# A change to a kernel

A Trainium2 kernel in raw Bass. Each change is traced through the code before it is run; then its result is given, and at the end why.

## The inputs

From the reference program:

~~~python
kernel_name = 'mk_macaron_d1_jaxref_r8_e076c8'
~~~

The reference program's inputs, by name, type and shape:

~~~text
L0_attn_hidden_states: float32 [8, 256, 256]
L0_attn_Wq: float32 [256, 192]
L0_attn_Wk: float32 [256, 192]
L0_attn_Wv: float32 [256, 384]
L0_attn_Wa: float32 [256, 6]
L0_attn_Wb: float32 [256, 6]
L0_attn_Wg: float32 [256, 384]
L0_attn_Wo: float32 [384, 256]
L0_attn_conv_wq: float32 [192, 4]
L0_attn_conv_wk: float32 [192, 4]
L0_attn_conv_wv: float32 [384, 4]
L0_attn_A_log: float32 [6]
L0_attn_dt_bias: float32 [6]
L0_attn_norm_weight: float32 [64]
L0_ffn_gate_w: float32 [8, 256]
L0_ffn_w1: float32 [8, 256, 176]
L0_ffn_w2: float32 [8, 176, 256]
L0_ffn_w3: float32 [8, 256, 176]
L0_ffn_sw1: float32 [256, 176]
L0_ffn_sw2: float32 [176, 256]
L0_ffn_sw3: float32 [256, 176]
~~~

## The kernel

This version passes the check below. Parts that the changes do not touch are left out, as marked.

~~~python
from contextlib import ExitStack
import concourse.bass as bass
from concourse import mybir
ALU = mybir.AluOpType
ACT = mybir.ActivationFunctionType
AX_X = mybir.AxisListType.X
F32 = mybir.dt.float32
F32R = mybir.dt.float32r
BF16 = mybir.dt.bfloat16
I32 = mybir.dt.int32
P = 128
B, T, D = 8, 256, 256
CH = 32
NQ = P // CH
NG = B // NQ
NC = T // CH
NT = NG * NC
KD = D // P
NP = NT // 2
TOK = NT * P
E, HID = 8, 176
NE = E + 1
UP = 2 * HID
HH = HID // 2
CHUNK = 512
NCHUNK = TOK // CHUNK
TPC = CHUNK // P
H, DK, DV = 6, 32, 64
QK, VD = H * DK, H * DV
FEAT = 2 * QK + VD
FM = FEAT // P
GAB = VD + 2 * H
KO = VD // P
INST = NT * H
# ... lines 35 to 37 left out
TAPS = 4
PAD = TAPS - 1
# ... lines 40 to 42 left out
GTOK = NC * P
# ... lines 44 to 47 left out
XR, YR, GR = 4, 4, 8
XS = 3
# ... lines 50 to 56 left out
LAST = [EXJ[g * GX + GX - 1] for g in range(NG)]
# ... lines 58 to 64 stand in the diff
    return (total - r + ring - 1) // ring
def shared_at(n):
    return [i for kind, i in JOBS if kind == "sh"].index(n) + 1
C_ID, C_TRI, C_STR, C_BLK = 0, P, 2 * P, 3 * P
# ... lines 69 to 77 left out
C_ALL = C_SLOT + GX + 1
# ... lines 79 to 98 left out
def macaron(nc, x, wq, wk, wv, wg, wa, wb, wo, cwq, cwk, cwv, a_log, dt_bias, nw, gate_w,
            w1, w2, w3, sw1, sw2, sw3, consts, out):
    ctx = ExitStack()
    base = (nc.sbuf_base + 63) // 64 * 64
    room = nc.sbuf_usable_end - base
    def at(name, off, shape, dt=F32):
        n = 4
        for s in shape[1:]:
            n *= s
        assert off + n <= room, (name, off + n, room)
        return nc.alloc_sbuf_tensor_at(name, shape, dt, offset=base + off)
# ... lines 110 to 118 stand in the diff
    o = 48 * KB
    ident = at("ident", o, [P, C_ALL])
# ... lines 121 to 123 left out
    moments = at("moments", o, [P, NT, 2])
    o += 4 * NT * 2
    vareps = at("vareps", o, [P, NT])
    o += 4 * NT
    stdev = at("stdev", o, [P, NT])
    o += 4 * NT
    rstd = at("rstd", o, [P, NT])
# ... lines 131 to 133 left out
    cw = at("cw", o, [P, FM, TAPS])
# ... lines 135 to 140 left out
    gh = at("gh", o + 4 * KD * E, [P, KD, E], F32R)
    gl = at("gl", o + 8 * KD * E, [P, KD, E], F32R)
    o += 12 * KD * E
    XN = (o + 63) // 64 * 64
    xn = at("xn", XN, [P, NT, D])
# ... lines 146 to 156 left out
    ffn = []
    for f in range(2):
# ... lines 159 to 166 left out
        for name, shape, dt in (("xin", [P, XR, D], F32), ("xh", [P, XS, KD, P], F32R), ("xl", [P, XS, KD, P], F32R),
# ... lines 168 to 186 left out
                n *= d
# ... lines 188 to 196 stand in the diff
    wqkv_r = at("wqkv_r", FEND, [P, KD, FEAT])
# ... lines 198 to 202 left out
    silug = at("silug", o, [P, NT, VD])
    o += 4 * NT * VD
    qkv = at("qkv", o, [P, NT, FEAT])
# ... lines 206 to 209 left out
    BR = o
    wqkvh = at("wqkvh", o, [P, KD, FEAT], F32R)
    wqkvl = at("wqkvl", o + 4 * KD * FEAT, [P, KD, FEAT], F32R)
    o += 8 * KD * FEAT
# ... lines 214 to 224 stand in the diff
    assert 12 * KD * FEAT >= SL and 2 * SL <= 8 * KD * (FEAT + GAB) + 4 * B * (PAD + T)
    dec = at("dec", BR, [P, INST, CH])
    kT = at("kT", BR + SL, [P, NT, QK])
    qgT = at("qgT", BR + 2 * SL, [P, NT, QK])
    kb = at("kb", YS, [P, NT // 2, QK])
    tt = at("tt", BR + 3 * SL, [P, INST, CH])
    assert o >= BR + 4 * SL
    ab = at("ab", o, [P, NT, 2 * H])
    o += 4 * NT * 2 * H
# ... lines 234 to 242 stand in the diff
    SB = 4 * NG * VD
    dlt, tmpS, tmpR = (at(n, TL + i * SB, [P, NG, VD]) for i, n in enumerate(["dlt", "tmpS", "tmpR"]))
# ... lines 245 to 250 left out
    R = at("R", XN, [P, NG, VD])
# ... lines 252 to 259 stand in the diff
    X = at("X", 16 * KB, [P, IH, CH, CH])
    U = at("U", 16 * KB + SL, [P, IH, CH, CH])
    S = at("S", 42 * KB, [P, 2, NG, VD])
    ps = ctx.enter_context(nc.psum_tensor("ps", [P, 8, 512], F32))
# ... lines 264 to 266 left out
    inv_in = nc.dram_tensor("inv_in", [NQ, INST, CH, CH], F32, kind="Internal").ap()
    names = (
# ... lines 269 to 277 stand in the diff
        "r_ok R_ok d_ok dlt_ok o_ok o_ev su_ok S_ok "
# ... lines 279 to 290 stand in the diff
            return s["y_ok"], NX * f + of_kind("ex", q)
        return s["sh_ok"], NT * f + of_kind("sh", q)
    @block.sync
    def _(sp):
        def load_up(f, e0, e1, sm):
            t = ffn[f]
            for k in range(KD):
                r = slice(k * P, (k + 1) * P)
                for w, sw, c in ((w1, sw1, slice(0, HID)), (w3, sw3, slice(HID, UP))):
                    if e0 == E:
                        sp.dma_start(t["r13"][:, E, k, c], sw[r, :]).then_inc(s[sm], 16)
                    else:
                        sp.dma_start(t["r13"][:, e0:e1, k, c],
                                     w[e0:e1, r, :].rearrange("e p h -> p e h")).then_inc(s[sm], 16)
        def load_shared_down(f, sm):
            for k in range(2):
                sp.dma_start(ffn[f]["r2"][:, E, k, :], sw2[k * HH:(k + 1) * HH, :]).then_inc(s[sm], 16)
        def load_down(f):
# ... lines 309 to 318 stand in the diff
            for i in range(GX * D // ZW):
                sp.dma_start(rows[:, i * ZW:(i + 1) * ZW], zero[:, :]).then_inc(s[f"zeroed{g}"], 16)
        def sorted_tiles(f):
# ... lines 322 to 336 left out
            for i in range(NX + 6):
                if i < NX:
# ... lines 339 to 357 stand in the diff
            sp.dma_start(wqkv_r[:, k, 0:QK], wq[r, :]).then_inc(s["rattn"], 16)
            sp.dma_start(wqkv_r[:, k, QK:2 * QK], wk[r, :]).then_inc(s["rattn"], 16)
# ... lines 360 to 390 left out
        sp.dma_start(inv_in.rearrange("q (n h) s t -> (q n) (h s t)", h=IH),
# ... lines 392 to 404 stand in the diff
        sp.wait_ge(s["o_ok"], NC)
# ... lines 406 to 417 stand in the diff
    def _(pe):
        def layernorm(ph, g):
            if ph == 0 and g == 0:
                pe.wait_ge(s["const_in"], 16)
            for n in range(g * NC, (g + 1) * NC):
                m = n // 2
                pe.wait_ge(s[("xn_even", "xn_odd")[n % 2]], NP * ph + m + 1)
                if n % 2 == 0 and m >= 4:
                    pe.wait_ge(s["xlo_ok"], NP * ph + m - 3)
                src = n % 4 if ph == 1 else n
                for k in range(KD):
                    mm = pe.transpose(ps[:, m % 4, k * 2 * P + (n % 2) * P:k * 2 * P + (n % 2) * P + P],
                                      xn[:, src, k * P:(k + 1) * P], ident[:, C_ID:C_ID + P])
                mm.then_inc(s["tr_ok"], 1)
# ... lines 432 to 446 stand in the diff
            t = ffn[f]
            chosen = t["chosen"]
            dst = ps[:, 4 + g, 320:320 + (NC + 1) * E]
            pe.matmul(dst, t["before_b"][:, :], chosen[:, g, :, :].rearrange("p n e -> p (n e)"), start=True, stop=False,
                      skip_group_check=True)
            for n in range(NC):
                later = NC - n
                mm = pe.matmul(ps[:, 4 + g, 320 + (n + 1) * E:320 + (NC + 1) * E].rearrange("p (n e) -> p n e", e=E),
                               t["ones_b"][:, :], chosen[:, g, n:n + 1, :].broadcast_to((P, later, E)),
                               start=False, stop=(n == NC - 1), skip_group_check=True)
            mm.then_inc(s["pos_ok"], 1)
        def feed_forward(f):
# ... lines 459 to 469 left out
            def up(q):
                kind, i = JOBS[q]
# ... lines 472 to 479 stand in the diff
                if kind == "sh":
                    pe.wait_ge(s["xlo_ok"], NP * 2 * f + i // 2 + 1)
                    tok = slice(i * P, (i + 1) * P)
# ... lines 483 to 501 left out
            def down(q):
                kind, i = JOBS[q]
# ... lines 504 to 511 stand in the diff
                dst = ps[:, 6 + q % 2, 0:D]
# ... lines 513 to 539 left out
        def project():
# ... lines 541 to 566 left out
            def turn(m):
                pe.wait_ge(s["conv_ok"], m + 1)
                for r in range(4):
# ... lines 570 to 578 stand in the diff
# ... lines 579 to 604 left out
        def grams(turn):
            pe.wait_ge(s["dec_ok"], INST * CH // 512)
            pe.wait_ge(s["ge_ok"], 1)
            for i in range(INST):
# ... lines 609 to 621 left out
                if i % 8 == 7:
# ... lines 623 to 629 stand in the diff
            pe.wait_ge(s["kE_ok"], 2)
            pe.wait_ge(s["wo_sc"], 3)
            def each(groups=range(NG)):
                for g in groups:
                    for h in range(H):
                        for q in range(NQ):
                            yield g, h, slice(CH * q, CH * q + CH), slice(h * DV, (h + 1) * DV)
# ... lines 637 to 648 stand in the diff
                pe.wait_ge(s["on_ok"], c + 1)
                for g in range(NG):
                    if c > 0:
# ... lines 652 to 676 stand in the diff
# ... lines 677 to 700 left out
# ... lines 701 to 709 stand in the diff
        layernorm(1, 1)
# ... lines 711 to 713 left out
# ... lines 714 to 727 stand in the diff
                act.activation(xn[:, n % 4 if ph == 1 else n, :], xres[:, n, :], ACT.Identity,
                               bias=offset[:, n:n + 1], scale=rstd[:, n:n + 1]).then_inc(s["xn_odd"], 1)
            act.wait_ge(s["offset_ok"], NG * ph + g + 1)
            base = g * NC
            normal(base + 1)
# ... lines 733 to 740 stand in the diff
                         ps[:, m % 4, :].rearrange("p (k t) -> p k t", k=KD)).then_inc(s["xhi_ok"], 1)
# ... lines 742 to 749 stand in the diff
            act.copy(ffn[f]["w13h"][:, E, :, :], ffn[f]["r13"][:, E, :, :]).then_inc(s["whi_sh"], 1)
# ... lines 751 to 760 left out
        def feed_forward(f):
# ... lines 762 to 787 left out
            for q in range(NJ + 2):
# ... lines 789 to 794 left out
# ... lines 795 to 806 stand in the diff
            act.copy(wqkvh[:, :, :], wqkv_r[:, :, :]).then_inc(s["attn_hi"], 1)
            act.copy(wgabh[:, :, :], wgab_r[:, :, :]).then_inc(s["attn_hi"], 1)
        def convolve():
# ... lines 810 to 820 left out
            def features(m):
# ... lines 822 to 839 stand in the diff
# ... lines 840 to 883 left out
        def chunk_steps():
            flat = "p n h -> p (n h)"
            def outputs(c):
# ... lines 887 to 893 stand in the diff
# ... lines 894 to 906 left out
            for c in range(NC + 2):
# ... lines 908 to 911 left out
                if c < NC:
# ... lines 913 to 929 stand in the diff
# ... lines 930 to 949 left out
    def _(pool):
# ... lines 951 to 961 left out
        def low_pair(f, p):
            t = ffn[f]
            pool.wait_ge(s["whi_p"], PAIRS * f + p + 1)
            for e in (2 * p, 2 * p + 1):
# ... lines 966 to 971 stand in the diff
            pool.wait_ge(s["xlo_ok"], NP * 2 * f + (g + 1) * NP // 2)
# ... lines 973 to 977 left out
        def gather(f, g):
# ... lines 979 to 981 left out
            for n in range(NC):
                for k in range(TOP):
# ... lines 984 to 986 left out
                    pool.indirect_dma_start(
                        t["yg"][:, slot % GR, :], None, sorted_y[g][:, :],
                        bass.IndirectOffsetOnAxis(ap=ffn[f]["posi"][:, g, n * TOP + k:n * TOP + k + 1], axis=0)
# ... lines 990 to 996 stand in the diff
            pool.tensor_tensor(wgabl[:, :, :], wgab_r[:, :, :], wgabh[:, :, :].bitcast(F32),
                               ALU.subtract).then_inc(s["attn_lo"], 1)
# ... lines 999 to 1010 stand in the diff
                q4 = qkv[:, half, 0:QK].rearrange("p n (h d) -> p n h d", d=DK)
# ... lines 1012 to 1031 left out
            pool.memset(U[:, :, :, :], 0.0).then_inc(s["u_init"], 1)
# ... lines 1033 to 1038 stand in the diff
                               ALU.mult).then_inc(s["kE_ok"], 1)
# ... lines 1040 to 1059 left out
        pool.wait_ge(s["const_in"], 16)
        constants_for_positions(0)
# ... lines 1062 to 1075 stand in the diff
        for p in range(PP):
# ... lines 1077 to 1082 left out
    def _(v):
        chain = [0]
        def link(ins):
            chain[0] += 1
            ins.then_inc(s["dch"], 1)
            v.wait_ge(s["dch"], chain[0])
# ... lines 1089 to 1095 stand in the diff
            else:
                v.wait_ge(s["st_ok"], NG if ph == 1 else NG + NC)
            for n in range(g * NC, (g + 1) * NC):
# ... lines 1099 to 1125 stand in the diff
            es = slice(2 * p, 2 * p + 2)
            v.tensor_tensor(t["w13l"][:, es, :, :], t["r13"][:, es, :, :], t["w13h"][:, es, :, :].bitcast(F32),
                            ALU.subtract).then_inc(s["wlo_v"], 1)
        def low_down(f):
            t = ffn[f]
# ... lines 1131 to 1136 stand in the diff
            gt = t["gt"][:, g]
# ... lines 1138 to 1144 stand in the diff
                                 ALU.mult))
# ... lines 1146 to 1178 left out
        def feed_forward(f):
# ... lines 1180 to 1236 left out
            v.wait_ge(s["cmb_ok"], NT * (f + 1))
            v.sem_inc(s["moe_ok"], 1)
# ... lines 1239 to 1263 stand in the diff
                    v.wait_ge(s["sq_ok"], 2 * m + r + 1)
# ... lines 1265 to 1273 left out
                v.scalar_tensor_tensor(out=m_["az"][:, :, :], in0=m_["z"][:, :, :], scalar=-1.0,
                                       in1=m_["z"][:, :, :], op0=ALU.mult, op1=ALU.max).then_inc(s["z_ok"], 1)
# ... lines 1276 to 1278 left out
                v.tensor_scalar(m_["isone"][:, :, :], m_["w"][:, :, :], 1.0, None, ALU.is_equal).then_inc(s["w_ok"], 1)
                link(v.tensor_scalar(m_["eb"][:, :, :], m_["eb"][:, :, :], 1.0, None, ALU.add))
# ... lines 1281 to 1284 left out
                v.tensor_tensor(m_["lnw"][:, :, :], m_["lnw"][:, :, :], m_["isone"][:, :, :], ALU.add)
# ... lines 1286 to 1288 left out
                link(v.tensor_tensor(m_["lnw"][:, :, :], m_["lnw"][:, :, :], m_["ez"][:, :, :], ALU.mult))
                link(v.tensor_tensor(m_["lnw"][:, :, :], m_["lnw"][:, :, :], m_["w"][:, :, :], ALU.mult))
                link(v.scalar_tensor_tensor(out=m_["sp"][:, :, :], in0=m_["z"][:, :, :], scalar=0.0,
                                            in1=m_["lnw"][:, :, :], op0=ALU.max, op1=ALU.add))
# ... lines 1293 to 1312 left out
            for r in range(2):
# ... lines 1314 to 1324 left out
                v.transpose(kq[:, 0, half, :], kb[:, :, :]).then_inc(s["qT_ok"], 1)
# ... lines 1326 to 1331 stand in the diff
                v.wait_ge(s["gm_ok"], r + 1)
# ... lines 1333 to 1348 left out
            link(v.tensor_tensor(small["bG"][:, :, :], small["beta"][:, :, :], G4, ALU.mult))
# ... lines 1350 to 1366 left out
        def chunk_steps():
            v.wait_ge(s["kE_ok"], 2)
# ... lines 1369 to 1385 stand in the diff
            def low(c):
                for g in range(NG):
                    v.wait_ge(s["oh_ok"], NG * c + g + 1)
                    v.tensor_tensor(ol[:, g, :, :].rearrange("p k t -> p (k t)"), ps[:, 6 + g, 0:KO * P],
                                    oh[:, g, :, :].rearrange("p k t -> p (k t)").bitcast(F32),
# ... lines 1391 to 1397 stand in the diff
                link(v.tensor_tensor(osq[:, :, :], ov, ov, ALU.mult))
                link(v.tensor_reduce(rms, osq[:, :, :].rearrange("p g (h d) -> p (g h) d", h=H), AX_X, ALU.add))
                v.tensor_scalar(rms, rms, 1.0 / DV, EPS, ALU.mult, ALU.add).then_inc(s["ost_ok"], 1)
            def state(c):
                v.wait_ge(s["su_ok"], c + 1)
                if c == 0:
                    v.tensor_copy(S[:, 1, :, :], ps[:, 0:2, 0:VD]).then_inc(s["S_ok"], 1)
# ... lines 1405 to 1427 stand in the diff
                if c < NC:
# ... lines 1429 to 1439 left out
                if c >= 2:
# ... lines 1441 to 1453 stand in the diff
# ... lines 1454 to 1462 left out
# ... lines 1463 to 1471 stand in the diff
# ... lines 1472 to 1495 left out
~~~

## The check

Each version is built for the chip and then run in the instruction-level simulator with its race detector on. The run must end, and the outputs must be finite and agree with the reference within bounds. A version can fail by a data race, a semaphore race, a deadlock, NaN or inf, wrong values, a read of memory that it has not written, or a refusal by the build. The simulator fills memory that was never written with NaN and refuses most reads of bytes that still belong to an earlier tile.

## Change 1, to the kernel above

~~~diff
--- before.py
+++ after.py
@@ -58,7 +58,7 @@
 POS1 = 4
 PAIRS = E // 2
 PP = 3
-LOWS, LOWV = PP, PAIRS - PP + 1
+LOW0 = PAIRS + 1
 def of_kind(kind, q):
     return sum(k == kind for k, _ in JOBS[:q + 1])
 def used(total, ring, r):
@@ -110,9 +110,6 @@
     def sem(name):
         return ctx.enter_context(nc.semaphore(name))
     KB = 1024
-    xres = at("xres", 0, [P, NT, D])
-    xhi = at("xhi", 16 * KB, [P, KD, TOK], F32R)
-    xlo = at("xlo", 32 * KB, [P, KD, TOK], F32R)
     xres = at("xres", 0, [P, NT, D])
     xhi = at("xhi", 16 * KB, [P, KD, TOK], F32R)
     xlo = at("xlo", 32 * KB, [P, KD, TOK], F32R)
@@ -188,9 +185,11 @@
             if name == "xin" and f == 0:
                 zero = at("zero", r, [P, ZW])
                 assert 4 * ZW <= 4 * XR * D + 4 * XS * KD * P
+            if name == "ysb":
+                t["scT"] = at(f"scT_{f}", r, [P, NG, GTOK])
             if name == "yg":
-                assert n >= 4 * NG * NC * E * E
-                t["gt"] = at(f"gt_{f}", r, [P, NG, NC, E, E])
+                assert n >= 8 * GTOK and 4 * YR * D == 4 * GTOK
+                t["gt"] = at(f"gt_{f}", r + 4 * GTOK, [P, NG, NC, E, E])
             r += n
         ffn.append(t)
     FEND = (r + 63) // 64 * 64
@@ -214,11 +213,11 @@
     wgabh = at("wgabh", o, [P, KD, GAB], F32R)
     wgabl = at("wgabl", o + 4 * KD * GAB, [P, KD, GAB], F32R)
     o += 8 * KD * GAB
-    cb = at("cb", o, [P, 2, B, PAD + T])
-    o += 8 * B * (PAD + T)
+    cb = at("cb", o, [P, 2, NT * NQ, PAD + CH])
+    o += 8 * NT * NQ * (PAD + CH)
     YS = o
-    ysum0 = at("ysum0", YS, [P, B, T])
-    y = at("y", o + 4 * B * T, [P, NG, NC, NQ, CH])
+    ysum0 = at("ysum0", YS, [P, NT * NQ, CH])
+    y = at("y", o + 4 * B * T, [P, NT * NQ, CH])
     o += 8 * B * T
     assert o <= FEND, (o, FEND)
     SL = 4 * INST * CH
@@ -234,9 +233,11 @@
     ss_qk = at("ss_qk", o, [P, NT, 2 * H])
     o += 4 * NT * 2 * H
     small = {}
-    for n in ["z", "az", "ez", "w", "lnw", "isone", "sp", "g", "eb", "beta", "bG", "orms", "ostd"]:
+    for n in ["z", "az", "ez", "w", "lnw", "isone", "sp", "g", "eb", "beta"]:
         small[n] = at("sm_" + n, o, [P, NT, H])
         o += 4 * NT * H
+    for n, dead in (("bG", 5), ("orms", 3), ("ostd", 2)):
+        small[n] = at("sm_" + n, o - 4 * NT * H * dead, [P, NT, H])
     ge = at("ge", o, [P, 3, INST])
     o += 12 * INST
     TL = o
@@ -252,8 +253,8 @@
     rhsd = at("rhsd", TL, [P, INST, CH])
     ltn = at("ltn", TL, [P, INST, CH])
     sqs = [at("sq0", XN, [P, NT // 2, P]), at("sq1", TL + 4 * TOK, [P, NT // 2, P])]
-    ysums = [ysum0, at("ysum1", TL, [P, B, T])] * (FM // 2)
-    ysums[FM - 1] = at("ysum5", 40 * KB, [P, B, T])
+    ysums = [ysum0, at("ysum1", TL, [P, NT * NQ, CH])] * (FM // 2)
+    ysums[FM - 1] = at("ysum5", 40 * KB, [P, NT * NQ, CH])
     o = TL + 5 * SB
     assert o >= TL + SL
     kq = at("kq", 16 * KB, [P, 2, NT, QK])
@@ -269,9 +270,9 @@
         "x_in0 x_in1 const_in rw_sh rw_sd rw_p0 rw_p1 rw_p2 rw_p3 rw_2 rgate rattn small_in x_out0 x_out1 tri_w tri_r inv_w inv_a inv_r "
         "init_ok zero_ok zeroed0 zeroed1 whi_sh whi_p whi_2 wlo_sh wlo_p wlo_v wgt_hi wgt_lo attn_hi attn_lo wo_sc "
         "st_ok ln_var ln_sd offset_ok xn_even xn_odd tr_ok xhi_ok xlo_ok "
-        "sc_ok sig_ok chosen_ok pos_ok posi_ok owner_ok disp0 disp1 "
+        "sc_ok sig_ok scT_ok chosen_ok pos_ok posi_ok owner_ok disp0 disp1 "
         "t1_ok xh_ok xl_ok up_ok silu_ok a_ok t2_ok ah_ok al_ok dn_ok y_ok sh_ok cmb_ok moe_ok "
-        "cbz pj_ok pj_ev tap_ok conv_ok tq_ok tq_ev dch "
+        "cbz pj_ok pj_ev halo_ok tap_ok conv_ok tq_ok tq_ev dch "
         "sq_ok l2_ss l2_sd unit_ok q_unit z_ok ez_ok w_ok lnw_ok g_ok beta_ok "
         "cum_ok ge_ok rhsd_ok dec_ok kb_ok qk_ok kT_ok qT_ok mask_ok gm_ok gm_ev scaled_ok kE_ok "
         "u_init row_ok inv_ok "
@@ -279,12 +280,16 @@
         "ost_ok osd_ok on_ok ot_ok oh_ok ol_ok wo_ok wo_ev").split()
     s = {n: sem(n) for n in names + [f"xin{r}" for r in range(XR)] + [f"yst{r}" for r in range(YR)]
          + [f"yg{r}" for r in range(GR)]}
-    def gview(r):
-        return r.rearrange("p (c b t) -> p c b t", c=TPC, b=NQ)
     def acc3(pe, dst, lh, ll, rh, rl, start, stop, **kw):
         pe.matmul(dst, ll, rh, start=start, stop=False, **kw)
         pe.matmul(dst, lh, rl, start=False, stop=False, **kw)
         return pe.matmul(dst, lh, rh, start=False, stop=stop, **kw)
+    def load_x(eng, g):
+        for b in range(B):
+            r, q = divmod(b, NQ)
+            eng.dma_start(xres[CH * q:CH * q + CH, g * NC + r:(g + 1) * NC:NG, :],
+                          x[b, g * T // 2:(g + 1) * T // 2].rearrange("(c t) d -> t c d", t=CH)
+                          ).then_inc(s[f"x_in{g}"], 16)
     block = ctx.enter_context(nc.Block())
     def evicted(f, q):
         if JOBS[q][0] == "ex":
@@ -309,10 +314,6 @@
             for k in range(2):
                 sp.dma_start(ffn[f]["r2"][:, 0:E, k, :],
                              w2[:, k * HH:(k + 1) * HH, :].rearrange("e p d -> p e d")).then_inc(s["rw_2"], 16)
-        def load_x(g):
-            for q in range(NQ):
-                sp.dma_start(xres[CH * q:CH * q + CH, g * NC:(g + 1) * NC, :],
-                             x[g * NQ + q].rearrange("(c t) d -> t c d", t=CH)).then_inc(s[f"x_in{g}"], 16)
         def clear_sorted(g):
             sp.wait_ge(s["zero_ok"], 1)
             rows = sorted_x[g].rearrange("(p r) d -> p (r d)", p=P)
@@ -339,19 +340,15 @@
                     load(i)
                 if i >= 6:
                     store(i - 6)
-        sp.dma_start(ident[:, :], consts[:, :]).then_inc(s["const_in"], 16)
+        load_x(sp, 0)
         for k in range(KD):
             sp.dma_start(gr[:, k, :], gate_w[k * P:(k + 1) * P, :]).then_inc(s["rgate"], 16)
-        load_x(0)
         load_up(0, E, NE, "rw_sh")
         load_shared_down(0, "rw_sd")
-        load_up(0, 0, 2, "rw_p0")
-        load_up(0, 2, 4, "rw_p1")
+        for p in range(PAIRS):
+            load_up(0, 2 * p, 2 * p + 2, f"rw_p{p}")
+        load_down(0)
         clear_sorted(0)
-        load_x(1)
-        load_up(0, 4, 6, "rw_p2")
-        load_up(0, 6, 8, "rw_p3")
-        load_down(0)
         clear_sorted(1)
         for k in range(KD):
             r = slice(k * P, (k + 1) * P)
@@ -392,13 +389,11 @@
                      U[:, :, :, :].rearrange("p h s t -> p (h s t)")).then_inc(s["inv_w"], 16)
         sp.wait_ge(s["inv_w"], 16)
         for sm, c in (("inv_a", slice(0, EARLY)), ("inv_r", slice(EARLY, NC))):
-            for g in range(NG):
-                n = slice((g * NC + c.start) * H, (g * NC + c.stop) * H)
-                for q in range(NQ):
-                    sp.dma_start(tt[CH * q:CH * q + CH, n, :],
-                                 inv_in[q, n].rearrange("n s t -> s n t")).then_inc(s[sm], 16)
-        sp.wait_ge(s["inv_r"], 16 * NQ * NG)
-        sp.wait_ge(s["inv_r"], 16 * NQ * NG)
+            n = slice(c.start * NG * H, c.stop * NG * H)
+            for q in range(NQ):
+                sp.dma_start(tt[CH * q:CH * q + CH, n, :],
+                             inv_in[q, n].rearrange("n s t -> s n t")).then_inc(s[sm], 16)
+        sp.wait_ge(s["inv_r"], 16 * NQ)
         load_up(1, E, NE, "rw_sh")
         for p in range(PAIRS):
             load_up(1, 2 * p, 2 * p + 2, f"rw_p{p}")
@@ -406,12 +401,11 @@
         load_shared_down(1, "rw_sd")
         load_down(1)
         sorted_tiles(1)
-        for n in range(0, NT, 2):
-            g, c = divmod(n, NC)
-            sp.wait_ge(s["cmb_ok"], NT + n + 2)
+        for c in range(NC):
+            sp.wait_ge(s["cmb_ok"], NT + NG * (c + 1))
             for q in range(0, NQ, 2):
-                sp.dma_start(out[g * NQ + q, c * CH:(c + 2) * CH].rearrange("(c t) d -> t c d", t=CH),
-                             xres[CH * q:CH * q + CH, n:n + 2, :]).then_inc(s["x_out0"], 16)
+                sp.dma_start(out[q:B:NQ, c * CH:(c + 1) * CH].rearrange("g t d -> t g d"),
+                             xres[CH * q:CH * q + CH, c * NG:(c + 1) * NG, :]).then_inc(s["x_out0"], 16)
         sp.wait_ge(s["x_out0"], 16 * NT // 2 * NQ // 2)
         sp.wait_ge(s["x_out1"], 16 * NT // 2 * NQ // 2)
     @block.tensor
@@ -432,15 +426,19 @@
         def scores(f, g):
             if g == 0:
                 pe.wait_ge(s["wgt_lo"], 1)
-            for c in range(NC):
-                n = g * NC + c
-                if c % 2 == 0:
-                    pe.wait_ge(s["xlo_ok"], NP * 2 * f + n // 2 + 1)
-                tok = slice(n * P, (n + 1) * P)
+            pe.wait_ge(s["xlo_ok"], NP * 2 * f + (g + 1) * NP // 2)
+            for i in range(2):
+                tok = slice((2 * g + i) * CHUNK, (2 * g + i + 1) * CHUNK)
                 for k in range(KD):
-                    mm = acc3(pe, ps[:, 4 + g, 256 + c * E:256 + (c + 1) * E], xhi[:, k, tok], xlo[:, k, tok],
-                              gh[:, k, :], gl[:, k, :], k == 0, k == KD - 1, skip_group_check=True)
-            mm.then_inc(s["sc_ok"], 1)
+                    mm = acc3(pe, ps[0:E, 4 + 2 * g + i, :], gh[:, k, :], gl[:, k, :], xhi[:, k, tok], xlo[:, k, tok],
+                              k == 0, k == KD - 1)
+                mm.then_inc(s["sc_ok"], 1)
+        def turn_scores(f, g):
+            pe.wait_ge(s["sig_ok"], NG * f + g + 1)
+            for n in range(NC):
+                mm = pe.transpose(ps[:, 4 + 2 * g, n * E:(n + 1) * E], ffn[f]["scT"][0:E, g, n * P:(n + 1) * P],
+                                  ident[0:E, C_ID:C_ID + E])
+            mm.then_inc(s["scT_ok"], 1)
         def positions(f, g):
             pe.wait_ge(s["chosen_ok"], NG * f + g + 1)
             pe.wait_ge(s["init_ok"], 3 * (f + 1))
@@ -472,8 +470,9 @@
                 if q == 0:
                     pe.wait_ge(s["wlo_sh"], 2 * f + 1)
                 if q in FIRST[:1]:
-                    pe.wait_ge(s["wlo_p"], LOWS * f + PP)
-                    pe.wait_ge(s["wlo_v"], LOWV * f + PAIRS - PP)
+                    pe.wait_ge(s["wlo_p"], LOW0 + PP if f == 1 else PAIRS)
+                    if f == 1:
+                        pe.wait_ge(s["wlo_v"], PAIRS - PP)
                 if q >= 2:
                     pe.wait_ge(s["a_ok"], NJ * f + q - 1)
                 dst = ps[:, q % 2, 0:UP]
@@ -504,8 +503,10 @@
                 if q == 0:
                     pe.wait_ge(s["wlo_sh"], 2 * f + 2)
                 if q in FIRST[:1]:
-                    pe.wait_ge(s["wlo_p"], LOWS * f + LOWS)
-                    pe.wait_ge(s["wlo_v"], LOWV * f + LOWV)
+                    if f == 0:
+                        pe.wait_ge(s["wlo_p"], LOW0)
+                    else:
+                        pe.wait_ge(s["wlo_v"], PAIRS - PP + 1)
                 pe.wait_ge(s["al_ok"], NJ * f + q + 1)
                 if q >= 2:
                     pe.wait_ge(*evicted(f, q - 2))
@@ -570,9 +571,8 @@
                     if m > 0:
                         pe.wait_ge(s["tq_ev"], 4 * (m - 1) + r + 1)
                     for i in range(4):
-                        g, c = divmod(4 * r + i, NC)
                         mm = pe.transpose(ps[:, 4 + r, i * P:(i + 1) * P],
-                                          y[:, g, c, :, :].rearrange("p b t -> p (b t)"),
+                                          y[:, (4 * r + i) * NQ:(4 * r + i + 1) * NQ, :].rearrange("p b t -> p (b t)"),
                                           ident[:, C_ID:C_ID + P])
                     mm.then_inc(s["tq_ok"], 1)
             features(0)
@@ -623,7 +623,7 @@
                     mm.then_inc(s["gm_ok"], 1)
             turn(FM - 1)
         def chunk_steps():
-            pe.wait_ge(s["inv_a"], 16 * NQ * NG)
+            pe.wait_ge(s["inv_a"], 16 * NQ)
             pe.wait_ge(s["gm_ev"], INST // 8)
             pe.wait_ge(s["tq_ev"], 4 * FM)
             pe.wait_ge(s["scaled_ok"], 1)
@@ -637,12 +637,12 @@
             def predict(c):
                 pe.wait_ge(s["S_ok"], c)
                 for g, h, r, v in each():
-                    mm = pe.matmul(ps[r, g, v], kT[r, g * NC + c, h * DK:(h + 1) * DK], S[r, c % 2, g, v],
+                    mm = pe.matmul(ps[r, g, v], kT[r, c * NG + g, h * DK:(h + 1) * DK], S[r, c % 2, g, v],
                                    start=True, stop=True)
                 mm.then_inc(s["r_ok"], 1)
             def within(c):
                 for g, h, r, v in each():
-                    mm = pe.matmul(ps[r, 4 + g, v], dec[r, (g * NC + c) * H + h, :], dlt[r, g, v],
+                    mm = pe.matmul(ps[r, 4 + g, v], dec[r, (c * NG + g) * H + h, :], dlt[r, g, v],
                                    start=(c == 0 and h == 0), stop=True, skip_group_check=True)
                 mm.then_inc(s["o_ok"], 1)
             def turn(c):
@@ -652,25 +652,25 @@
                         pe.wait_ge(s["wo_ev"], NG * (c - 1) + g + 1)
                     for k in range(KO):
                         mm = pe.transpose(ps[:, 6 + g, k * P:(k + 1) * P],
-                                          qkv[:, g * NC + c, 2 * QK + k * P:2 * QK + (k + 1) * P],
+                                          qkv[:, c * NG + g, 2 * QK + k * P:2 * QK + (k + 1) * P],
                                           ident[:, C_ID:C_ID + P])
                     mm.then_inc(s["ot_ok"], 1)
             def deltas(c):
                 pe.wait_ge(s["R_ok"], c + 1)
                 if c == EARLY:
-                    pe.wait_ge(s["inv_r"], 16 * NQ * NG)
+                    pe.wait_ge(s["inv_r"], 16 * NQ)
                 for g, h, r, v in each():
-                    mm = pe.matmul(ps[r, 2 + g, v], tt[r, (g * NC + c) * H + h, :], R[r, g, v],
+                    mm = pe.matmul(ps[r, 2 + g, v], tt[r, (c * NG + g) * H + h, :], R[r, g, v],
                                    start=True, stop=True)
                 mm.then_inc(s["d_ok"], 1)
             def across(c, g):
                 pe.wait_ge(s["o_ev"], c)
                 for g, h, r, v in each([g]):
-                    pe.matmul(ps[r, 4 + g, v], qgT[r, g * NC + c, h * DK:(h + 1) * DK], S[r, c % 2, g, v],
+                    pe.matmul(ps[r, 4 + g, v], qgT[r, c * NG + g, h * DK:(h + 1) * DK], S[r, c % 2, g, v],
                               start=(h == 0), stop=False, skip_group_check=True)
             def update(c):
                 for g, h, r, v in each():
-                    mm = pe.matmul(ps[r, g, v], qkv[r, g * NC + c, QK + h * DK:QK + (h + 1) * DK],
+                    mm = pe.matmul(ps[r, g, v], qkv[r, c * NG + g, QK + h * DK:QK + (h + 1) * DK],
                                    dlt[r, g, v], start=True, stop=True)
                 mm.then_inc(s["su_ok"], 1)
             def project_out(c):
@@ -701,9 +701,11 @@
         def front(f):
             layernorm(2 * f, 0)
             scores(f, 0)
-            positions(f, 0)
+            turn_scores(f, 0)
             layernorm(2 * f, 1)
             scores(f, 1)
+            turn_scores(f, 1)
+            positions(f, 0)
         front(0)
         feed_forward(0)
         layernorm(1, 0)
@@ -714,14 +716,17 @@
         feed_forward(1)
     @block.scalar
     def _(act):
+        def deviation_of(ph, g):
+            act.wait_ge(s["ln_var"], NG * ph + g + 1)
+            cs = slice(g * NC, (g + 1) * NC)
+            act.activation(stdev[:, cs], vareps[:, cs], ACT.Sqrt).then_inc(s["ln_sd"], 1)
         def layernorm(ph, g):
             if g == 0 and ph == 1:
                 act.wait_ge(s["moe_ok"], 1)
             if g == 0 and ph == 2:
                 act.wait_ge(s["wo_ev"], NT)
-            act.wait_ge(s["ln_var"], NG * ph + g + 1)
-            cs = slice(g * NC, (g + 1) * NC)
-            act.activation(stdev[:, cs], vareps[:, cs], ACT.Sqrt).then_inc(s["ln_sd"], 1)
+            if ph != 0:
+                deviation_of(ph, g)
             def normal(n):
                 if ph == 1 and n >= 4:
                     act.wait_ge(s["tr_ok"], NT * ph + n - 3)
@@ -733,8 +738,8 @@
             normal(base + 3)
             if ph == 2 and g == 0:
                 act.wait_ge(s["wlo_sh"], 3)
-                act.wait_ge(s["wlo_p"], LOWS + PP)
-                act.wait_ge(s["wlo_v"], LOWV + PAIRS - PP)
+                act.wait_ge(s["wlo_p"], LOW0 + PP)
+                act.wait_ge(s["wlo_v"], PAIRS - PP)
             for m in range(base // 2, base // 2 + NP // 2):
                 act.wait_ge(s["tr_ok"], NT * ph + 2 * m + 2)
                 act.copy(xhi[:, :, m * 2 * P:(m + 1) * 2 * P],
@@ -742,8 +747,8 @@
                 if 2 * m + 5 < base + NC:
                     normal(2 * m + 5)
         def sigmoid(f, g):
-            act.wait_ge(s["sc_ok"], NG * f + g + 1)
-            act.activation(ffn[f]["sc"][:, g, :, :].rearrange("p n e -> p (n e)"), ps[:, 4 + g, 256:256 + NC * E],
+            act.wait_ge(s["sc_ok"], 2 * (NG * f + g + 1))
+            act.activation(ffn[f]["scT"][0:E, g, :], ps[0:E, 4 + 2 * g:6 + 2 * g, :].rearrange("p b t -> p (b t)"),
                            ACT.Sigmoid).then_inc(s["sig_ok"], 1)
         def high_shared_up(f):
             act.wait_ge(s["rw_sh"], 16 * 4 * (f + 1))
@@ -795,12 +800,11 @@
                 if q >= 2 and JOBS[q - 2][0] == "ex":
                     result(q - 2)
         def store_results():
-            for n in range(0, NT, 2):
-                g, c = divmod(n, NC)
-                act.wait_ge(s["cmb_ok"], NT + n + 2)
+            for c in range(NC):
+                act.wait_ge(s["cmb_ok"], NT + NG * (c + 1))
                 for q in range(1, NQ, 2):
-                    act.dma_start(out[g * NQ + q, c * CH:(c + 2) * CH].rearrange("(c t) d -> t c d", t=CH),
-                                  xres[CH * q:CH * q + CH, n:n + 2, :]).then_inc(s["x_out1"], 16)
+                    act.dma_start(out[q:B:NQ, c * CH:(c + 1) * CH].rearrange("g t d -> t g d"),
+                                  xres[CH * q:CH * q + CH, c * NG:(c + 1) * NG, :]).then_inc(s["x_out1"], 16)
         def project():
             act.wait_ge(s["rattn"], 16 * 13)
             act.wait_ge(s["moe_ok"], 1)
@@ -822,18 +826,16 @@
                 for ch in range(NCHUNK):
                     n = job[0]
                     job[0] += 1
-                    g, half = divmod(ch, 2)
                     act.wait_ge(s["pj_ok"], n + 1)
                     if m >= 2:
                         act.wait_ge(s["conv_ok"], m - 1)
-                    t0 = PAD + half * TPC * CH
-                    act.copy(cb[:, m % 2, g * NQ:(g + 1) * NQ, t0:t0 + TPC * CH].rearrange(
-                        "p b (c t) -> p c b t", c=TPC), gview(ps[:, n % 4, :])).then_inc(s["pj_ev"], 1)
+                    act.copy(cb[:, m % 2, ch * TPC * NQ:(ch + 1) * TPC * NQ, PAD:],
+                             ps[:, n % 4, :].rearrange("p (n t) -> p n t", t=CH)).then_inc(s["pj_ev"], 1)
                 if m == 1:
                     act.wait_ge(s["attn_lo"], 2)
                     act.wait_ge(s["wo_sc"], 3)
                 act.wait_ge(s["pj_ev"], job[0])
-                act.activation(ysums[m][:, :, :], cb[:, m % 2, :, PAD:PAD + T], ACT.Copy,
+                act.activation(ysums[m][:, :, :], cb[:, m % 2, :, PAD:], ACT.Copy,
                                scale=cw[:, m, PAD:PAD + 1]).then_inc(s["tap_ok"], 1)
             def gate_tiles(r):
                 for i in range(4 * r, 4 * r + 4):
@@ -887,7 +889,7 @@
                 act.wait_ge(s["o_ok"], c + 1)
                 act.wait_ge(s["R_ok"], c + 1)
                 for g in range(NG):
-                    e = act.copy(qkv[:, g * NC + c, 2 * QK:FEAT], ps[:, 4 + g, 0:VD])
+                    e = act.copy(qkv[:, c * NG + g, 2 * QK:FEAT], ps[:, 4 + g, 0:VD])
                 e.then_inc(s["o_ev"], 1)
             def high(c):
                 for g in range(NG):
@@ -913,17 +915,21 @@
                     deltas(c)
                 if 0 < c <= NC:
                     deviation(c - 1)
+        act.dma_start(ident[:, :], consts[:, :]).then_inc(s["const_in"], 16)
+        load_x(act, 1)
         act.wait_ge(s["rgate"], 32)
         act.copy(gh[:, :, :], gr[:, :, :]).then_inc(s["wgt_hi"], 1)
+        deviation_of(0, 0)
         layernorm(0, 0)
         high_shared_up(0)
+        deviation_of(0, 1)
         high_shared_down(0)
         sigmoid(0, 0)
+        layernorm(0, 1)
         high_pair(0, 0)
         high_pair(0, 1)
+        sigmoid(0, 1)
         high_pair(0, 2)
-        layernorm(0, 1)
-        sigmoid(0, 1)
         high_pair(0, 3)
         high_down(0)
         feed_forward(0)
@@ -966,6 +972,13 @@
                 ins = pool.tensor_tensor(t["w13l"][:, e, :, :], t["r13"][:, e, :, :], t["w13h"][:, e, :, :].bitcast(F32),
                                          ALU.subtract)
             ins.then_inc(s["wlo_p"], 1)
+        def low_down(f):
+            t = ffn[f]
+            pool.wait_ge(s["whi_2"], f + 1)
+            for e in range(E):
+                ins = pool.tensor_tensor(t["w2l"][:, e, :, :], t["r2"][:, e, :, :], t["w2h"][:, e, :, :].bitcast(F32),
+                                         ALU.subtract)
+            ins.then_inc(s["wlo_p"], 1)
         def dispatch(f, g):
             pool.wait_ge(s["posi_ok"], NG * f + g + 1)
             pool.wait_ge(s[f"zeroed{g}"], 16 * 4)
@@ -990,7 +1003,7 @@
                     ).then_inc(s[f"yg{slot % GR}"], 16)
         def attention():
             pool.wait_ge(s["moe_ok"], 1)
-            pool.memset(cb[:, :, :, 0:PAD], 0.0).then_inc(s["cbz"], 1)
+            pool.memset(cb[:, :, 0:B, 0:PAD], 0.0).then_inc(s["cbz"], 1)
             pool.wait_ge(s["attn_hi"], 2)
             pool.tensor_tensor(wqkvl[:, :, :], wqkv_r[:, :, :], wqkvh[:, :, :].bitcast(F32),
                                ALU.subtract).then_inc(s["attn_lo"], 1)
@@ -999,12 +1012,20 @@
             pool.wait_ge(s["wo_sc"], 2)
             pool.tensor_tensor(wol[:, :, :], wo_r[:, :, :], woh[:, :, :].bitcast(F32),
                                ALU.subtract).then_inc(s["wo_sc"], 1)
+            def halo(m, evicted):
+                pool.wait_ge(s["pj_ev"], evicted)
+                pool.tensor_copy(cb[:, m % 2, B:, 0:PAD],
+                                 cb[:, m % 2, 0:(NC - 1) * B, CH:CH + PAD]).then_inc(s["halo_ok"], 1)
+            halo(0, NCHUNK)
+            for m in range(1, FM - 1):
+                halo(m, NCHUNK * (m + 1) + 4 * (m - 1))
             pool.wait_ge(s["g_ok"], 1)
             pool.wait_ge(s["conv_ok"], 4)
             pool.wait_ge(s["l2_ss"], 6)
             gall = small["g"][:, :, :].rearrange("p n h -> p (n h)")
             pool.tensor_tensor(rhsd[:, :, :], gall.unsqueeze(2).broadcast_to((P, INST, CH)),
                                incl.unsqueeze(1).broadcast_to((P, INST, CH)), ALU.mult).then_inc(s["rhsd_ok"], 1)
+            halo(FM - 1, FM * NCHUNK + NT)
             pool.wait_ge(s["unit_ok"], 1)
             for r in range(2):
                 half = slice(r * NT // 2, (r + 1) * NT // 2)
@@ -1033,6 +1054,7 @@
             pool.wait_ge(s["u_init"], 1)
             pool.memset(U[:, :, :, :].rearrange("p h s t -> p h (s t)")[:, :, 0:CH * CH:CH + 1],
                         1.0).then_inc(s["u_init"], 1)
+        def weighted_values():
             pool.wait_ge(s["tq_ev"], 4 * FM)
             vv = qkv[:, :, 2 * QK:FEAT].rearrange("p n (h d) -> p n h d", h=H)
             pool.tensor_tensor(vv, vv, small["beta"][:, :, :].unsqueeze(3).broadcast_to((P, NT, H, DV)),
@@ -1062,14 +1084,16 @@
         pool.wait_ge(s["wgt_hi"], 1)
         pool.tensor_tensor(gl[:, :, :], gr[:, :, :], gh[:, :, :].bitcast(F32), ALU.subtract).then_inc(s["wgt_lo"], 1)
         low_shared(0)
-        for p in range(PP):
+        for p in range(PAIRS):
             low_pair(0, p)
+        low_down(0)
         dispatch(0, 0)
         dispatch(0, 1)
         gather(0, 0)
         gather(0, 1)
         attention()
         first_rows()
+        weighted_values()
         pool.wait_ge(s["wo_ev"], NT)
         constants_for_positions(1)
         low_shared(1)
@@ -1089,7 +1113,7 @@
         def layernorm_stats(ph, g):
             cs = slice(g * NC, (g + 1) * NC)
             if ph == 0:
-                v.wait_ge(s[f"x_in{g}"], 16 * NQ)
+                v.wait_ge(s[f"x_in{g}"], 16 * B)
                 for n in range(g * NC, (g + 1) * NC):
                     e = v.bn_stats(stats[:, n, :], xres[:, n, :])
                 link(e)
@@ -1099,27 +1123,35 @@
                 e = v.bn_aggr(moments[:, n, :], stats[:, n, :])
             link(e)
             v.tensor_scalar(vareps[:, cs], moments[:, cs, 1], EPS, None, ALU.add).then_inc(s["ln_var"], 1)
-        def layernorm(ph, g):
+        def normals(ph, g):
             cs = slice(g * NC, (g + 1) * NC)
             v.wait_ge(s["ln_sd"], NG * ph + g + 1)
             link(v.reciprocal(rstd[:, cs], stdev[:, cs]))
             v.scalar_tensor_tensor(out=offset[:, cs], in0=moments[:, cs, 0], scalar=-1.0, in1=rstd[:, cs],
                                    op0=ALU.mult, op1=ALU.mult).then_inc(s["offset_ok"], 1)
-            def normal(n):
-                if ph == 1 and n >= 4:
-                    v.wait_ge(s["tr_ok"], NT * ph + n - 3)
-                v.tensor_scalar(xn[:, n % 4 if ph == 1 else n, :], xres[:, n, :], moments[:, n, 0:1], rstd[:, n:n + 1],
-                                ALU.subtract, ALU.mult).then_inc(s["xn_even"], 1)
             base = g * NC
-            normal(base)
-            normal(base + 2)
+            normal(ph, base)
+            normal(ph, base + 2)
+            if ph == 0:
+                normal(ph, base + 4)
+                normal(ph, base + 6)
+        def normal(ph, n):
+            if ph == 1 and n >= 4:
+                v.wait_ge(s["tr_ok"], NT * ph + n - 3)
+            v.tensor_scalar(xn[:, n % 4 if ph == 1 else n, :], xres[:, n, :], moments[:, n, 0:1], rstd[:, n:n + 1],
+                            ALU.subtract, ALU.mult).then_inc(s["xn_even"], 1)
+        def low_parts(ph, g):
+            base = g * NC
             for m in range(base // 2, base // 2 + NP // 2):
-                if 2 * m + 4 < base + NC:
-                    normal(2 * m + 4)
+                if 2 * m + 4 < base + NC and ph != 0:
+                    normal(ph, 2 * m + 4)
                 v.wait_ge(s["xhi_ok"], NP * ph + m + 1)
                 c = slice(m * 2 * P, (m + 1) * 2 * P)
                 v.tensor_tensor(xlo[:, :, c], ps[:, m % 4, :].rearrange("p (k t) -> p k t", k=KD),
                                 xhi[:, :, c].bitcast(F32), ALU.subtract).then_inc(s["xlo_ok"], 1)
+        def layernorm(ph, g):
+            normals(ph, g)
+            low_parts(ph, g)
         def low_pair(f, p):
             t = ffn[f]
             v.wait_ge(s["whi_p"], PAIRS * f + p + 1)
@@ -1131,6 +1163,9 @@
             v.wait_ge(s["whi_2"], f + 1)
             v.tensor_tensor(t["w2l"][:, 0:E, :, :], t["r2"][:, 0:E, :, :], t["w2h"][:, 0:E, :, :].bitcast(F32),
                             ALU.subtract).then_inc(s["wlo_v"], 1)
+        def take_scores(f, g):
+            v.wait_ge(s["scT_ok"], NG * f + g + 1)
+            link(v.tensor_copy(ffn[f]["sc"][:, g], ps[:, 4 + 2 * g, 0:NC * E].rearrange("p (n e) -> p n e", e=E)))
         def route(f, g):
             t = ffn[f]
             sc, rank, less, m01, mt = (t[n][:, g] for n in ("sc", "rank", "less", "m01", "mt"))
@@ -1138,7 +1173,6 @@
             flat = "p n a b -> p n (a b)"
             pick = ident[:, C_TWO:C_TWO + E].unsqueeze(1).broadcast_to((P, NC, E))
             pick1 = ident[:, C_ONE:C_ONE + E].unsqueeze(1).broadcast_to((P, NC, E))
-            v.wait_ge(s["sig_ok"], NG * f + g + 1)
             link(v.tensor_tensor(gt, sc.unsqueeze(2).broadcast_to((P, NC, E, E)),
                                  sc.unsqueeze(3).broadcast_to((P, NC, E, E)), ALU.is_ge))
             link(v.tensor_tensor(gt.rearrange(flat), gt.rearrange(flat), tie.unsqueeze(1).broadcast_to((P, NC, E * E)),
@@ -1239,25 +1273,19 @@
         def convolve():
             m_ = small
             def tap(m, i):
-                link(v.scalar_tensor_tensor(out=ysums[m][:, :, :], in0=cb[:, m % 2, :, i:i + T],
+                link(v.scalar_tensor_tensor(out=ysums[m][:, :, :], in0=cb[:, m % 2, :, i:i + CH],
                                             scalar=cw[:, m, i:i + 1], in1=ysums[m][:, :, :],
                                             op0=ALU.mult, op1=ALU.add))
             def taps(m):
                 v.wait_ge(s["tap_ok"], m + 1)
-                v.wait_ge(s["cbz"], 1)
+                v.wait_ge(s["halo_ok"], m + 1)
                 for i in range(1, PAD):
                     tap(m, i)
             def last_tap(m):
                 if m > 0:
                     v.wait_ge(s["tq_ok"], 4 * m)
-                for b in range(B):
-                    g, q = divmod(b, NQ)
-                    e = v.scalar_tensor_tensor(out=y[:, g, :, q, :],
-                                               in0=cb[:, m % 2, b, 0:T].rearrange("p (c t) -> p c t", t=CH),
-                                               scalar=cw[:, m, 0:1],
-                                               in1=ysums[m][:, b, :].rearrange("p (c t) -> p c t", t=CH),
-                                               op0=ALU.mult, op1=ALU.add)
-                e.then_inc(s["conv_ok"], 1)
+                v.scalar_tensor_tensor(out=y[:, :, :], in0=cb[:, m % 2, :, 0:CH], scalar=cw[:, m, 0:1],
+                                       in1=ysums[m][:, :, :], op0=ALU.mult, op1=ALU.add).then_inc(s["conv_ok"], 1)
             def square_sums(m):
                 per = P // DK
                 for r in range(2):
@@ -1326,6 +1354,7 @@
                 v.wait_ge(s["q_unit"], r + 1)
                 v.transpose(kq[:, 1, half, :], qkv[:, half, 0:QK]).then_inc(s["qk_ok"], 1)
             v.wait_ge(s["tap_ok"], FM)
+            v.wait_ge(s["halo_ok"], FM)
             for r in range(INST // 8):
                 if r % (INST // 16) == 0:
                     v.wait_ge(s["mask_ok"], 2 + 2 * (r // (INST // 16)))
@@ -1369,17 +1398,17 @@
             heads = "p g (h d) -> p g h d"
             flat = "p n h -> p (n h)"
             def residues(c):
-                vb = qkv[:, c:NT:NC, 2 * QK:FEAT]
+                vb = qkv[:, c * NG:(c + 1) * NG, 2 * QK:FEAT]
                 if c == 0:
                     v.tensor_copy(R[:, :, :], vb).then_inc(s["R_ok"], 1)
                     return
                 v.wait_ge(s["r_ok"], c)
-                bg = small["bG"][:, c:NT:NC, :].unsqueeze(3).broadcast_to((P, NG, H, DV))
+                bg = small["bG"][:, c * NG:(c + 1) * NG, :].unsqueeze(3).broadcast_to((P, NG, H, DV))
                 link(v.tensor_tensor(tmpR[:, :, :].rearrange(heads, h=H),
                                      ps[:, 0:2, 0:VD].rearrange(heads, h=H), bg, ALU.mult))
                 v.tensor_tensor(R[:, :, :], vb, tmpR[:, :, :], ALU.subtract).then_inc(s["R_ok"], 1)
                 if c < NC - 1:
-                    gt = ge[:, 2, :].rearrange("p (n h) -> p n h", h=H)[:, c:NT:NC, :].unsqueeze(3).broadcast_to(
+                    gt = ge[:, 2, :].rearrange("p (n h) -> p n h", h=H)[:, c * NG:(c + 1) * NG, :].unsqueeze(3).broadcast_to(
                         (P, NG, H, DV))
                     link(v.tensor_tensor(tmpS[:, :, :].rearrange(heads, h=H), S[:, c % 2, :, :].rearrange(heads, h=H), gt,
                                          ALU.mult))
@@ -1391,7 +1420,7 @@
                                     ALU.subtract).then_inc(s["ol_ok"], 1)
             def mean_square(c):
                 cs = slice(c * NG * H, (c + 1) * NG * H)
-                ov = qkv[:, c:NT:NC, 2 * QK:FEAT]
+                ov = qkv[:, c * NG:(c + 1) * NG, 2 * QK:FEAT]
                 rms = small["orms"][:, :, :].rearrange(flat)[:, cs]
                 v.wait_ge(s["o_ev"], c + 1)
                 v.wait_ge(s["R_ok"], min(c + 2, NC))
@@ -1405,23 +1434,23 @@
                 else:
                     v.tensor_tensor(S[:, (c + 1) % 2, :, :], tmpS[:, :, :], ps[:, 0:2, 0:VD], ALU.add).then_inc(s["S_ok"], 1)
             def normalize(c):
-                ov = qkv[:, c:NT:NC, 2 * QK:FEAT]
+                ov = qkv[:, c * NG:(c + 1) * NG, 2 * QK:FEAT]
                 ov4 = ov.rearrange(heads, h=H)
                 std = small["ostd"][:, :, :].rearrange(flat)[:, c * NG * H:(c + 1) * NG * H]
                 v.wait_ge(s["osd_ok"], c + 1)
                 link(v.reciprocal(std, std))
                 r4 = std.rearrange("p (g h) -> p g h", g=NG).unsqueeze(3).broadcast_to((P, NG, H, DV))
                 link(v.tensor_tensor(ov4, ov4, r4, ALU.mult))
-                v.tensor_tensor(ov, ov, silug[:, c:NT:NC, :], ALU.mult).then_inc(s["on_ok"], 1)
+                v.tensor_tensor(ov, ov, silug[:, c * NG:(c + 1) * NG, :], ALU.mult).then_inc(s["on_ok"], 1)
             def residual(c):
                 for g in range(NG):
-                    n = g * NC + c
+                    n = c * NG + g
                     v.wait_ge(s["wo_ok"], NG * c + g + 1)
                     v.tensor_tensor(xres[:, n, :], xres[:, n, :], ps[:, 6 + g, 0:D], ALU.add).then_inc(s["wo_ev"], 1)
             def statistics(c):
                 v.wait_ge(s["wo_ev"], NG * (c + 1))
                 for g in range(NG):
-                    n = g * NC + c
+                    n = c * NG + g
                     e = v.bn_stats(stats[:, n, :], xres[:, n, :])
                 e.then_inc(s["st_ok"], 1)
             for c in range(NC + 2):
@@ -1441,13 +1470,14 @@
                     residual(c - 2)
             statistics(NC - 1)
         layernorm_stats(0, 0)
-        layernorm(0, 0)
+        normals(0, 0)
         layernorm_stats(0, 1)
+        low_parts(0, 0)
+        normals(0, 1)
+        take_scores(0, 0)
+        low_parts(0, 1)
         route(0, 0)
-        layernorm(0, 1)
-        for p in range(PP, PAIRS):
-            low_pair(0, p)
-        low_down(0)
+        take_scores(0, 1)
         feed_forward(0)
         for g in range(NG):
             layernorm_stats(1, g)
@@ -1463,9 +1493,11 @@
         layernorm_stats(2, 0)
         layernorm(2, 0)
         layernorm_stats(2, 1)
-        route(1, 0)
         low_down(1)
         layernorm(2, 1)
+        take_scores(1, 0)
+        route(1, 0)
+        take_scores(1, 1)
         feed_forward(1)
     ctx.close()
 _INS = ["hidden_states", "Wq", "Wk", "Wv", "Wg", "Wa", "Wb", "Wo", "conv_wq", "conv_wk", "conv_wv",
~~~

### Trace

Step 1. Hunks in order.
- LOWS and LOWV give way to LOW0 = PAIRS+1 = 5.
- A duplicate xres/xhi/xlo declaration goes.
- scT is placed at ysb and `gt` moves 4*GTOK into yg.
- cb becomes [2, 64, 35]; ysum and y become [64, 32].
- bG, orms and ostd alias earlier small tiles.
- Names scT_ok and halo_ok are added.
- load_x is shared by two queues, in tile order n = c*NG + g.
- inv loads, output stores and waits are recounted.
- PE scores are transposed (banks 4..7) and turn_scores is new.
- Chunk indices change to c*NG+g.
- ACT's deviation is split out, with a new sigmoid, eviction and order.
- Pool gets low_down, halo and a separate weighted_values.
- DVE's layernorm is split, take_scores added, the convolution reshaped, the order changed.

Step 2. Low-part counts. Pool in f=0 runs four low_pair and one low_down, so wlo_p = 5. `up` waits for 4, `down` for LOW0 = 5. In f=1 Pool adds PP = 3, giving 8 = LOW0+PP. DVE now counts only from f=1: pair 3 gives wlo_v 1, low_down(1) gives 2, matching PAIRS-PP and PAIRS-PP+1. The call of low_pair(1,3) is in lines left out.

Step 3. Input layout. For g=1, b=5: r=1, q=1, xres rows 32..63, tiles 9, 11, 13, 15, from x[5, 128:256]. Tile 9 = 4*2+1, that is c=4, batch half 1. Eight DMAs give 128 = 16*B. Output c takes tiles 2c, 2c+1 and batches q, q+4, which agrees. Each store queue issues 8*2 = 16 DMAs; 256 is awaited and 16*16//2*4//2 = 256. cmb_ok reaches NT+2(c+1) before the pair is stored.

Step 4. Does moving constants to ACT's queue leave a reader early? PE waits const_in at its first layernorm and Pool waits too. DVE's route reads ident after scT_ok, which PE raises after that wait. Ordered.

Step 5. Phase 0 cycle check.
- ACT: deviation 0, layernorm(0,0), shared up, deviation 1 (ln_var 2), sigmoid(0,0), layernorm(0,1), sigmoid(0,1).
- DVE: stats 0, normals 0, stats 1, low_parts 0, normals 1, take_scores 0, low_parts 1, route 0, take_scores 1.
- PE: transposes, scores 0, turn 0 (sig_ok 1), transposes, scores 1, turn 1, positions 0.

DVE raises ln_var 2 before needing ACT's copies for low_parts, so deviation 1 is met. turn 0 needs sigmoid 0, which needs sc_ok 2, after xlo_ok 4. low_parts 1 needs xhi_ok 5, from ACT, behind PE's transposes after turn 0. positions 0 needs route 0, which precedes nothing PE still owes. Tile m=4 in bank 0 waits xlo_ok 1. No cycle.

Step 6. Phase 2. PE's turn_scores(1,0) blocks layernorm(2,1) until sig_ok 3. ACT's order there is left out, but previously positions(1,0) stood at that place and needed the same sigmoid through chosen_ok, so those unseen lines must already put sigmoid first. DVE does not route before layernorm(2,1) now, and PE does not ask for positions until later.

Step 7. Score PSUM. gh[:,k,:] is [128,8], the moving operand [128,512]; output [8,512] fills one bank. Six matmuls, the first with start. sc_ok is 2 per group, and the wait is 2*(NG*f+g+1). The sigmoid reads 1024 elements of banks 4+2g and 5+2g and writes scT[0:8, g, 1024]. The transposes rewrite bank 4+2g after sig_ok; each takes [8,128] with an 8x8 identity to [128,8]. take_scores waits scT_ok and is linked. Could `down` write banks 6 and 7 while these are read? Job 0 waits al_ok 1; the PE already passed sig_ok for bank 7. For bank 6, DVE's work on the job comes after the linked take_scores(0,1). The producer of al_ok is left out, but its input chain includes feed_forward on DVE. positions(0,0) overwrites bank 4 only after chosen_ok, behind take_scores(0,0).

Step 8. scT bytes. ysb holds 4*4*256 = 4096 bytes; scT is 8192, so it runs 4096 into yg (8192). gt takes the last 4096 (4*2*8*64). No overlap if yg follows ysb; the order of the list is left out. Expert results and gathers write there only after routing. Closed as far as printed.

Step 9. Convolution. Entry index is n*4+q = c*8+b. Eviction of chunk ch writes entries 16ch..16ch+15, 32 values from column 3. memset covers entries 0..7; halo copies entries 0..55, columns 32..34, to entries 8..63, columns 0..2: the last three tokens of chunk c-1, same batch. Tap i reads i..i+31, final tap 0..31. Correct, and the copy's source and destination columns are disjoint.

Step 10. Halo waits: 4, 8, 16, 24, 32, then 40. These match features(0), features(1), then a gate group of four before each later feature; 24+16 = 40. The interleaving is left out. Write-after-read: ACT's eviction for m waits conv_ok m-1, and halo(m) waits for that eviction, so old taps are finished. ACT's later overwrite waits conv_ok m+1, behind DVE's halo_ok m+1. The removed cbz wait: Pool's memset precedes halo(0), and each core handles its own partitions in order, so the cross-core warning of the Trainium skill's GPSIMD Engine Reference does not bite; the halo's increment covers the memset.

Step 11. Is halo(5), after rhsd, a cycle? Pool needs g_ok, conv_ok 4, l2_ss 6, then pj_ev 40. ACT's features(5) needs conv_ok 4. DVE's wait for halo_ok 6 stands after q_unit, which Pool gives after halo(5). DVE's tap 4 needs only halo(4). No printed edge closes a loop.

Step 12. Bytes from BR: weights 18624, cb 17920, so YS = 36544, y ends 52928. cb half 0 ends 27584, kT ends 24576 inside it. kb starts at YS, beyond cb half 1, still live for m=5. qgT ends 36864 and overlapped half 1 and kb before too. tt ends 49152 under o. cb grows 1344 and the small tiles shrink 1152, net 192 beyond; FEND and room cannot be totalled.

Step 13. Aliases: ten tiles of 384. bG lands on isone, orms on g, ostd on eb. isone and eb feed only the earlier softplus and beta chain. g is last read by rhsd and the cumulative sums; orms is written after DVE waits kE_ok 2, behind Pool's rhsd.

Step 14. Inverse: n = 0..EARLY*12, then the rest; four DMAs each, 64 = 16*NQ. tt, dec, kT, qkv, bG, silug and residual all use c*NG+g. weighted_values waits tq_ev 24 and runs after first_rows; chunk steps still wait kE_ok 2. The solve does not read v, so no cycle shows.

Step 15. Weighing. Routing groups now hold time halves; the slot capacity GX is left out and is a small risk, as are space and the unseen gate order. The riskiest new access is DVE's tap over halo columns, closed by `v.wait_ge(s["halo_ok"], m + 1)` and the counts of Step 10. No fault stands, so a pass is forecast.

Verdict before the run: it passes the check (chance of passing: 80 in 100).

### Result

The version failed with a data race.

~~~text
RaceCondition: Single-core race (core 0)
WRITE(tt_164) without proper synchronization with prior op READ(y_159) which is PE instruction #1796, but this WRITE is only synchronized with PE instructions through #1795. The current op is SDMA packets on HWDGE queue of SP (qSPDynamicHW) engines 0,1,2,3,4,5,6,7,8,9,10,11,12,13,14,15 (#176 on engine 0).
Prior Instruction I-4673 :  PE Matmult wait:S[tq_ev]>=17 out=[dt.float32@ps_set+2048:[[4096, 128], [1, 128]]] in=[dt.float32@ident_52_set:[[880, 128], [1, 128]], dt.float32@y_159_set:[[2048, 128], [1, 128]]] start_tensor_calc=True stop_tensor_calc=True is_transpose=True tile_size=(128, 128) tile_position=(0, 0) 
Current Instruction I-477 :  SP DMACopy out=[dt.float32@tt_164_set+768:[[3072, 32], [32, 72], [1, 32]]] in=[dt.float32@inv_in_set+24576:[[32, 32], [1024, 72], [1, 32]]] queue=qSPDynamicHW mode=Copy oob_is_err=True cce_op=AluOpType.bypass single_packet=False ant_dge_precooked=True  update:S[inv_r]+=16
~~~

## Trying a fix

The write is SP's q = 0 `inv_r` load: `tt` instances 24 to 95. The read is PE's transpose of `y` tile 0: `tq_ev` >= 17 is 4*(m-1)+r+1 with m = 5, r = 0, in `turn(FM - 1)` after the grams. From BR, `y` spans 44736 to 52928 and the load 39936 to 49152, so tiles 0 to 8 are hit. Both layouts overlapped before too. The order came from Pool's `tq_ev` wait for 4*FM, which stood before `first_rows()`, likely the start of the solve that SP awaits. The change moved it into `weighted_values`, after `first_rows()`. `inv_w` then proves nothing about the last turn. SP needs that wait before the loads; putting it back into Pool would undo the reordering. PE's own wait in `chunk_steps` comes too late for SP.

~~~diff
--- before.py
+++ after.py
@@ -389,4 +389,5 @@
                      U[:, :, :, :].rearrange("p h s t -> p (h s t)")).then_inc(s["inv_w"], 16)
         sp.wait_ge(s["inv_w"], 16)
+        sp.wait_ge(s["tq_ev"], 4 * FM)
         for sm, c in (("inv_a", slice(0, EARLY)), ("inv_r", slice(EARLY, NC))):
             n = slice(c.start * NG * H, c.stop * NG * H)
~~~

The count 24 follows the eviction of all four groups of the last turn, so every read of `y` precedes both loads and SP's later weight loads. The last turn needs `conv_ok` and earlier evictions, nothing that SP issues after this wait, and PE awaits the same 24 before its chunk steps, so no new cycle shows. The remaining risk is another overlap in left-out solve lines that leaned on Pool's earlier wait, or a later fault hidden by this race. Chance of passing: 77 in 100.

The patched version passed the check.

The passing run confirms that the missing order before the `tt` loads was the fault; the patched version was not run on a chip. The patch cures the race and keeps the change. It gives up overlap of the `inv_a` load with the last turn and its eviction. That load ends at `BR`+39936, below `y`; a wait before `inv_r` alone, on `tq_ok`, would cover the reads of `y`, but was not run. That the solve starts in `first_rows()` rests on left-out lines, as the try's "likely" says.

## Why change 1 failed

The deciding rule is that a write over bytes another engine reads needs a semaphore path from that read. It is in the message and in the Trainium skill's architecture page: engines synchronize only through semaphores. Before the change, Pool's wait for the last evictions most likely gave everything behind the solve that path, SP's loads included; the lines that link the solve to SP are left out. A chip is exposed too, though how often it would corrupt is not run.

The trace in hindsight. Step 14 saw the move: "weighted_values waits tq_ev 24 and runs after first_rows". It then asked only about a cycle: "The solve does not read v, so no cycle shows." It assumed that the wait protected nothing but Pool's own access to v, and did not ask which later writes had inherited it.

Step 12 had the needed addresses, "y ends 52928" and "tt ends 49152 under o", but did not compare `tt` with `y`, with which it shares 4416 bytes per partition. That comparison, with SP's `sp.wait_ge(s["inv_w"], 16)` just before the loads, would have raised the question of a path, which the patched version supplies. Step 15's "No fault stands" was therefore false.

The sums of Step 12 that are printed and the halo counts of Step 10 recount correctly.

To carry over. When a wait is moved later on one engine, list every write downstream of its old place that reuses memory, here a DMA behind the solve, and find for each an ordering path from the earlier reads and writes of those bytes.
